# A change to a kernel

A Trainium2 kernel in raw Bass. Each change is traced through the code before it is run; then its result is given, and at the end why.

## The inputs

From the reference program:

~~~python
kernel_name = 'mk_decoder_preln_d2_seqx_r8_a07fb5'
~~~

The reference program's inputs, by name, type and shape:

~~~text
x: float32 [1, 1024, 128]
ctx_768: float32 [1, 6404, 96]
L0_attn_w_q: float32 [128, 128]
L0_attn_w_k: float32 [128, 128]
L0_attn_w_v: float32 [128, 128]
L0_attn_w_o: float32 [128, 128]
L0_xattn_wq: float32 [128, 128]
L0_xattn_bq: float32 [128]
L0_xattn_wk: float32 [96, 128]
L0_xattn_bk: float32 [128]
L0_xattn_wv: float32 [96, 128]
L0_xattn_bv: float32 [128]
L0_xattn_wo: float32 [128, 128]
L0_xattn_bo: float32 [128]
L0_ffn_rw1: float32 [128, 512]
L0_ffn_rb1: float32 [512]
L0_ffn_rw2: float32 [512, 8]
L0_ffn_rb2: float32 [8]
L0_ffn_W1: float32 [8, 128, 512]
L0_ffn_b1: float32 [8, 512]
L0_ffn_W2: float32 [8, 512, 128]
L0_ffn_b2: float32 [8, 128]
L1_attn_Wq: float32 [128, 128]
L1_attn_bq: float32 [128]
L1_attn_Wdown: float32 [128, 32]
L1_attn_bdown: float32 [32]
L1_attn_Wup: float32 [32, 256]
L1_attn_bup: float32 [256]
L1_attn_Wout: float32 [128, 128]
L1_attn_bout: float32 [128]
L1_xattn_w_q: float32 [128, 1024]
L1_xattn_w_kv: float32 [96, 2048]
L1_xattn_w_out: float32 [1024, 128]
L1_xattn_b_out: float32 [128]
L1_ffn_Wg: float32 [128, 8]
L1_ffn_bg: float32 [8]
L1_ffn_W1: float32 [8, 128, 512]
L1_ffn_W2: float32 [8, 512, 128]
L1_ffn_W3: float32 [8, 128, 512]
~~~

## The kernel

This version passes the check below. Parts that the changes do not touch are left out, as marked.

~~~python
from contextlib import ExitStack
import numpy as np
import concourse.bass as bass
from concourse import mybir
from concourse.alu_op_type import AluOpType as ALU
F32, BF16, F32R = mybir.dt.float32, mybir.dt.bfloat16, mybir.dt.float32r
ACT = mybir.ActivationFunctionType
AX = mybir.AxisListType.X
P = 128
T, D = 1024, 128
TT = T // P
HALF = 512
HALVES = T // HALF
HEADS, DH = 16, D // 16
NCTX, DC = 6404, 96
KT = -(-NCTX // P)
NPAD = KT * P
LAST_ROWS = NCTX - (KT - 1) * P
EPS = 1e-5
MASKED = -1e30
GROUP = 4
GROUPS = HEADS // GROUP
PARTS = 3
ONE_ROW = PARTS * 32
DH2 = 64
FF, FC, EXPERTS = 512, 4, 8
LATENT = 32
class Mem:
    def __init__(self, nc, stack, prefix):
        self.nc, self.stack, self.prefix, self.sems = nc, stack, prefix, []
        stack.callback(self.zero_semaphores)
    def zero_semaphores(self):
        if self.sems:
            self.nc.clear_and_free_semaphores(self.sems)
            self.nc.all_engine_barrier()
    def sb(self, name, shape, dtype=F32):
        return self.stack.enter_context(self.nc.sbuf_tensor(f"{self.prefix}_{name}", shape, dtype))
    def sem(self, name):
        self.sems.append(self.nc.alloc_semaphore(name=f"{self.prefix}_{name}"))
        return self.sems[-1]
def chained(engine, sem):
    count = [0]
    def step(instruction):
        count[0] += 1
        instruction.then_inc(sem, 1)
        engine.wait_ge(sem, count[0])
    return step
def flat(t):
    return t.rearrange("p a b -> p (a b)")
# ... lines 50 to 77 left out
        def _(pool):
            pool.memset(power[:, :], -0.5).then_inc(power_set, 1)
            pool.wait_ge(power_set, 1)
            pool.wait_ge(var_ready, 1)
            pool.tensor_tensor(rstd[:, :], var[:, :], power[:, :], ALU.pow).then_inc(rstd_ready, 1)
        @block.tensor
        def _(pe):
            pe.wait_ge(xn_ready, 1)
            for t in range(TT):
                i = pe.transpose(PS[:, t // 4, (t % 4) * P:(t % 4 + 1) * P], xn[:, t, :], ident[:, :])
                if t % 4 == 3:
                    i.then_inc(turned, 1)
        @block.scalar
        def _(act):
            act.wait_ge(turned, 2)
            act.activation(xnT[:, HALF:T], PS[:, 1, :], ACT.Copy).then_inc(copied, 1)
def project_small_heads(nc, name, m, PS, keysT, krows, nkeys, wk, wv, qsrcT, wq, bq, kparts, qparts, Vall):
# ... lines 95 to 97 left out
    with ExitStack() as stack:
# ... lines 99 to 127 left out
        def _(act):
            for n, (kind, c, w) in enumerate(fills):
                act.wait_ge(filled, n + 1)
                if n >= 2:
                    act.wait_ge(part3, n - 1)
                    act.wait_ge(out[n % 2], 16 * PARTS * (n // 2))
                act.activation(biased[:, n % 2, 0:w], PS[:, n % 2, 0:w], ACT.Identity,
                               bias=bq if kind == "q" and bq is not None else 0.0).then_inc(biased_ok, 1)
                act.wait_ge(biased_ok, n + 1)
                act.activation(parts[:, n % 2, 0, 0:w], biased[:, n % 2, 0:w], ACT.Copy).then_inc(part1, 1)
                act.wait_ge(rest1, n + 1)
                act.activation(parts[:, n % 2, 1, 0:w], rest[:, n % 2, 0:w], ACT.Copy).then_inc(part2, 1)
# ... lines 140 to 155 left out
        def _(pool):
            pool.memset(Vall[:, 0:ntiles, :, DH:DH + 1], 1.0).then_inc(ones_set, 1)
            if nkeys % P:
                pool.wait_ge(ones_set, 1)
                pool.memset(Vall[:, ntiles - 1, :, DH:DH + 1], 0.0).then_inc(ones_set, 1)
                pool.wait_ge(ones_set, 2)
                pool.memset(Vall[0:nkeys % P, ntiles - 1, :, DH:DH + 1], 1.0).then_inc(ones_set, 1)
        @block.sync
        def _(sp):
            for n, (kind, c, w) in enumerate(fills):
                sp.wait_ge(part3, n + 1)
                dst = qparts if kind == "q" else kparts
                for j in range(PARTS):
                    sp.dma_start(dst[j, :, c:c + w], parts[:, n % 2, j, 0:w]).then_inc(out[n % 2], 16)
            for b in range(2):
                sp.wait_ge(out[b], 16 * PARTS * ((len(fills) - b + 1) // 2))
def attend_small_heads(nc, name, PS, ident, identb, ones_col, nkeys, kparts, qparts, Vall, O, causal=None):
# ... lines 173 to 175 left out
    WIDE = 4 * HALF
# ... lines 177 to 183 left out
    NMAX, NEXP = len(max_chunks), GROUP * ntiles
    def halves(kt):
        return [hf for hf in range(HALVES) if not causal or kt * P < (hf + 1) * HALF]
    last_tile = [max(kt for kt in range(ntiles) if hf in halves(kt)) for hf in range(HALVES)]
    LOADS = 2 * PARTS * PARTS
    PSf = PS[:, :, :].rearrange("p a b -> p (a b)")
    with ExitStack() as stack:
# ... lines 191 to 202 left out
        scored, exped, pv_done, out_copied, out_turned, inverted, normed = (
            m.sem("scored"), m.sem("exped"), m.sem("pv_done"), m.sem("out_copied"), m.sem("out_turned"),
            m.sem("inverted"), m.sem("normed"))
        block = stack.enter_context(nc.Block())
        ZEROS = 5
        @block.gpsimd
        def _(pool):
            pool.memset(Kst[:, :, :], 0.0).then_inc(zeroed, 1)
            pool.memset(Qst[:, :, :], 0.0).then_inc(zeroed, 1)
            pool.memset(Vst[:, :, :, :], 0.0).then_inc(zeroed, 1)
            pool.memset(prob[:, :, :], 0.0).then_inc(zeroed, 1)
            pool.wait_ge(zeroed, 4)
            pool.memset(Kst[ONE_ROW:ONE_ROW + 1, :, 0:nkeys], 1.0).then_inc(zeroed, 1)
            pool.wait_ge(zeroed, ZEROS)
            with pool.Fori(0, GROUPS) as g:
                pool.tensor_copy(Vst[:, :, :, 0:DH + 1],
                                 Vall[:, 0:ntiles, bass.ds(g * GROUP, GROUP), :]).then_inc(staged, 1)
                pool.wait_ge(pv_done, (g + 1) * ntiles)
        @block.sync
        def _(sp):
            sp.wait_ge(zeroed, ZEROS)
            def load(rows):
                for j in range(PARTS):
                    for i in range(PARTS):
                        r = 32 * j + 8 * i
                        for part, stack_, src in ((j, Kst, kparts), (i, Qst, qparts)):
                            w = npad if stack_ is Kst else T
                            sp.dma_start(stack_[r:r + DH, :, 0:w], src[part, rows, 0:w].rearrange(
                                "(h d) n -> d h n", d=DH)).then_inc(loaded, 16)
# ... lines 232 to 236 left out
        def _(pe):
            pe.wait_ge(zeroed, ZEROS)
            with pe.Fori(0, GROUPS) as g:
# ... lines 240 to 261 left out
                pe.wait_ge(staged, g + 1)
                def weigh(kt):
                    pe.wait_ge(exped, g * NEXP + GROUP * (kt + 1))
                    for hf in halves(kt):
                        for j in range(GROUP):
                            i = pe.matmul(PS[32 * j:32 * j + 32, 6 + hf, :], Vst[:, kt, j, :],
                                          prob[:, (kt % 2) * GROUP + j, hf * HALF:(hf + 1) * HALF],
                                          start=(kt == 0), stop=(kt == last_tile[hf]), tile_position=(0, 32 * j))
                    i.then_inc(pv_done, 1)
                for kt in range(ntiles):
                    for j in range(GROUP):
# ... lines 273 to 295 left out
        def _(act):
            act.wait_ge(zeroed, ZEROS)
            with act.Fori(0, GROUPS) as g:
# ... lines 299 to 302 left out
                for kt in range(ntiles):
                    for j in range(GROUP):
                        n = kt * GROUP + j
                        act.wait_ge(scored, g * NEXP + (n + 1))
                        if j == 0 and kt >= 2:
                            act.wait_ge(pv_done, g * ntiles + (kt - 1))
                        h0 = halves(kt)[0]
                        b = 2 * (n % 3)
                        act.activation(prob[:, (kt % 2) * GROUP + j, h0 * HALF:T],
                                       PSf[:, (b + h0) * HALF:(b + HALVES) * HALF], ACT.Exp,
                                       scale=scale).then_inc(exped, 1)
                act.wait_ge(pv_done, (g + 1) * ntiles)
                act.activation(heads_out[:, :], PSf[:, 6 * HALF:8 * HALF], ACT.Copy).then_inc(out_copied, 1)
        @block.vector
        def _(dve):
            with dve.Fori(0, GROUPS) as g:
                for c, (j, qt, k0, w, piece) in enumerate(max_chunks):
                    dve.wait_ge(max_scored, g * NMAX + (c + 1))
                    at = (c % 2) * WIDE
                    dve.tensor_reduce(top_piece[:, j * TT + qt, piece:piece + 1], PSf[:, at:at + w], AX,
                                      ALU.max).then_inc(max_reduced, 1)
                dve.wait_ge(max_reduced, (g + 1) * NMAX)
                dve.tensor_reduce(top[:, :], top_piece[:, :, :], AX, ALU.max).then_inc(top_ready, 1)
                for j in (2, 3):
                    dve.wait_ge(top_turned, g * GROUP + (j + 1))
# ... lines 328 to 337 left out
def attend_context_heads(nc, name, PS, ident, kparts, qparts, Vall, O):
    scale = 1.0 / float(np.sqrt(DH))
    WIDE = 4 * HALF
    CHUNK = 4
    NCH = -(-KT // CHUNK)
    NEXP = GROUP * KT
    first_items = [(j, qt, k0, min(WIDE, NCTX - k0), k0 // WIDE)
                   for j in range(GROUP) for qt in range(TT) for k0 in range(0, NCTX, WIDE)]
    FIRST_PIECES = -(-NCTX // WIDE)
    items = [(c, j, qt) for c in range(NCH) for j in range(GROUP) for qt in range(TT)]
    NMAX, NFIRST = len(items), len(first_items)
    BEHIND = 5
    PER_STEP = 8
    ORDER = ("max", 0, "max", "max", 1, "max", "half 0", "max", 2, "max", "half 1", "max", 3, "max")
    plan, taken = [], 0
    for kt in range(KT):
# ... lines 354 to 356 left out
        plan.append(items[taken - n:taken])
    left = items[taken:]
    def width(c):
        return min(CHUNK * P, NCTX - c * CHUNK * P)
    def loads_of(c, n):
        return n * ((NCH + 1 - c % 2) // 2) + (c // 2 + 1)
    PSf = PS[:, :, :].rearrange("p a b -> p (a b)")
    with ExitStack() as stack:
# ... lines 365 to 378 left out
        q_moved = m.sem("q_moved")
        scored, exped, pv_done, out_copied, out_turned, inverted, normed = (
            m.sem("scored"), m.sem("exped"), m.sem("pv_done"), m.sem("out_copied"), m.sem("out_turned"),
            m.sem("inverted"), m.sem("normed"))
        block = stack.enter_context(nc.Block())
        ZEROS = 5
        @block.gpsimd
        def _(pool):
            pool.memset(Kst[:, :, :], 0.0).then_inc(zeroed, 1)
            pool.memset(Qnext[:, :, :], 0.0).then_inc(zeroed, 1)
            pool.memset(Vst[:, :, :, :], 0.0).then_inc(zeroed, 1)
            pool.wait_ge(zeroed, 4)
            pool.memset(Kst[ONE_ROW:ONE_ROW + 1, :, 0:NCTX], 1.0).then_inc(zeroed, 1)
            pool.wait_ge(zeroed, ZEROS)
            with pool.Fori(0, GROUPS) as g:
                pool.tensor_copy(Vst[:, :, :, 0:DH + 1],
                                 Vall[:, 0:KT, bass.ds(g * GROUP, GROUP), :]).then_inc(staged, 1)
                pool.wait_ge(pv_done, (g + 1) * KT)
        @block.sync
        def _(sp):
            def load(stack_, src, rows, cols, done):
                for j in range(PARTS):
                    for i in range(PARTS):
                        r = 32 * j + 8 * i
                        part = j if stack_ is Kst else i
                        sp.dma_start(stack_[r:r + DH, :, cols], src[part, rows, cols].rearrange(
                            "(h d) n -> d h n", d=DH)).then_inc(done, 16)
# ... lines 406 to 408 left out
            with sp.Fori(0, GROUPS - 1) as g:
# ... lines 410 to 412 left out
                for c in range(NCH):
                    end = min(KT, (c + 1) * CHUNK)
                    sp.wait_ge(scored, g * NEXP + GROUP * end)
                    load(Kst, kparts, rows, slice(c * CHUNK * P, end * P), chunk_loaded[c % 2])
        @block.tensor
        def _(pe):
            LOADS = 16 * PARTS * PARTS
            def turn(n):
                pe.wait_ge(top_ready, n)
                for j in range(GROUP):
                    if j >= 2:
                        pe.wait_ge(top_negated, (n - 1) * GROUP + (j - 1))
                    for t in range(TT):
                        at = (j % 2) * T + t * P
                        i = pe.matmul(PSf[ONE_ROW:ONE_ROW + 1, at:at + P], top[:, j * TT + t:j * TT + t + 1],
                                      ident[:, :], start=True, stop=True, tile_position=(0, ONE_ROW))
                    i.then_inc(top_turned, 1)
            def group(g, last):
                done = [0]
                def take_max(item):
# ... lines 433 to 435 left out
                    if n == 0:
                        pe.wait_ge(q_loaded, (g + 2) * LOADS)
                        pe.wait_ge(normed, g + 1)
                    if j == 0 and qt == 0:
                        pe.wait_ge(chunk_loaded[c % 2], loads_of(c, g) * LOADS)
                    if n >= 2:
# ... lines 442 to 445 left out
                def score(kt, j):
                    n = kt * GROUP + j
                    if n >= 2:
                        pe.wait_ge(exped, g * NEXP + (n - 1))
                    for hf in range(HALVES):
                        i = pe.matmul(PS[:, 2 * (n % 2) + hf, :], Kst[:, j, kt * P:(kt + 1) * P],
                                      Qst[:, j, hf * HALF:(hf + 1) * HALF], start=True, stop=True)
                    i.then_inc(scored, 1)
                def weigh(kt, hf):
                    if hf == 0:
                        pe.wait_ge(exped, g * NEXP + GROUP * (kt + 1))
                    for j in range(GROUP):
                        i = pe.matmul(PS[32 * j:32 * j + 32, 4 + hf, :], Vst[:, kt, j, :],
                                      prob[:, (kt % 2) * GROUP + j, hf * HALF:(hf + 1) * HALF],
                                      start=(kt == 0), stop=(kt == KT - 1), tile_position=(0, 32 * j))
                    if hf == 1:
                        i.then_inc(pv_done, 1)
                pe.wait_ge(top_negated, (g + 1) * GROUP)
                pe.wait_ge(staged, g + 1)
                for kt in range(KT):
                    todo = [] if last else list(plan[kt])
                    for what in ORDER:
                        if what == "max":
                            if todo:
                                take_max(todo.pop(0))
                        elif isinstance(what, int):
                            score(kt, what)
                        elif kt >= 1:
                            weigh(kt - 1, int(what[-1]))
                todo = [] if last else list(left)
                for item in todo[:4]:
                    take_max(item)
                weigh(KT - 1, 0)
                weigh(KT - 1, 1)
                for item in todo[4:]:
                    take_max(item)
                if not last:
                    turn(g + 2)
                pe.wait_ge(out_copied, g + 1)
                if last:
                    pe.wait_ge(normed, g + 1)
                for t in range(TT):
# ... lines 488 to 507 left out
        def _(act):
            def move(n):
                act.wait_ge(q_loaded, n * (16 * PARTS * PARTS))
                for j in range(GROUP):
                    act.activation(Qst[:, j, :], Qnext[:, j, :], ACT.Copy).then_inc(q_moved, 1)
            def negate(n):
                act.wait_ge(q_moved, n * GROUP)
                for j in range(0, GROUP, 2):
                    act.wait_ge(top_turned, (n - 1) * GROUP + (j + 1))
                    if j >= 2:
                        act.wait_ge(top_negated, (n - 1) * GROUP + j)
                    act.activation(Qst[ONE_ROW:ONE_ROW + 1, j, :], PSf[ONE_ROW:ONE_ROW + 1, 0:T],
                                   ACT.Copy, scale=-1.0).then_inc(top_negated, 1)
            def group(g, last):
                for kt in range(KT):
                    for j in range(GROUP):
                        n = kt * GROUP + j
                        act.wait_ge(scored, g * NEXP + (n + 1))
                        if j == 0 and kt >= 2:
                            act.wait_ge(pv_done, g * KT + (kt - 1))
                        act.activation(prob[:, (kt % 2) * GROUP + j, :],
                                       PSf[:, (n % 2) * T:(n % 2 + 1) * T], ACT.Exp, scale=scale).then_inc(exped, 1)
                act.wait_ge(pv_done, (g + 1) * KT)
                act.activation(heads_out[:, :], PSf[:, 4 * HALF:6 * HALF], ACT.Copy).then_inc(out_copied, 1)
                if not last:
                    move(g + 2)
                    negate(g + 2)
# ... lines 535 to 541 left out
        def _(dve):
            def negate(n):
                dve.wait_ge(q_moved, n * GROUP)
                for j in range(1, GROUP, 2):
                    dve.wait_ge(top_turned, (n - 1) * GROUP + (j + 1))
                    dve.wait_ge(top_negated, (n - 1) * GROUP + j)
                    dve.tensor_scalar(Qst[ONE_ROW:ONE_ROW + 1, j, :], PSf[ONE_ROW:ONE_ROW + 1, T:2 * T],
                                      -1.0, None, ALU.mult).then_inc(top_negated, 1)
            def finish(g):
                dve.wait_ge(out_turned, g + 1)
                turned = PSf[:, 6 * HALF:8 * HALF].rearrange("p (t j c) -> p t j c", t=TT, j=GROUP)
                dve.reciprocal(inv[:, :, :], turned[:, :, :, DH:DH + 1].rearrange("p t j c -> p t (j c)")
                               ).then_inc(inverted, 1)
                dve.wait_ge(inverted, g + 1)
                rows = slice(g * 32, g * 32 + 32) if isinstance(g, int) else bass.ds(g * 32, 32)
                dve.tensor_tensor(O[:, :, rows].rearrange("p t (j d) -> p t j d", d=DH),
                                  turned[:, :, :, 0:DH], inv[:, :, :].unsqueeze(3).to_broadcast([P, TT, GROUP, DH]),
                                  ALU.mult).then_inc(normed, 1)
            dve.memset(Qst[:, :, :], 0.0).then_inc(zeroed, 1)
            for n, (j, qt, k0, w, piece) in enumerate(first_items):
                dve.wait_ge(first_scored, n + 1)
                at = (n % 2) * WIDE
                dve.tensor_reduce(top_piece[:, j * TT + qt, piece:piece + 1], PSf[:, at:at + w], AX,
                                  ALU.max).then_inc(first_reduced, 1)
            dve.wait_ge(first_reduced, NFIRST)
            dve.tensor_reduce(top[:, :], top_piece[:, :, 0:FIRST_PIECES], AX, ALU.max).then_inc(top_ready, 1)
            negate(1)
            dve.memset(inv[:, :, :], 1.0).then_inc(normed, 1)
            with dve.Fori(0, GROUPS - 1) as g:
                for n, (c, j, qt) in enumerate(items):
                    dve.wait_ge(max_scored, g * NMAX + (n + 1))
                    dve.tensor_reduce(top_piece[:, j * TT + qt, c:c + 1], PS[:, 6 + n % 2, 0:width(c)], AX,
                                      ALU.max).then_inc(max_reduced, 1)
                dve.wait_ge(max_reduced, (g + 1) * NMAX)
                dve.tensor_reduce(top[:, :], top_piece[:, :, :], AX, ALU.max).then_inc(top_ready, 1)
                negate(g + 2)
                finish(g)
            finish(GROUPS - 1)
def project_out(nc, name, PS, O, x, w, bias_row, ones_row, ident):
    with ExitStack() as stack:
        m = Mem(nc, stack, name)
        OT = m.sb("OT", [P, T])
# ... lines 584 to 586 left out
        def _(pe):
            for t in range(TT):
                i = pe.transpose(PS[:, t // 4, (t % 4) * P:(t % 4 + 1) * P], O[:, t, :], ident[:, :])
                if t % 4 == 3:
                    i.then_inc(turned, 1)
            pe.wait_ge(copied, 2)
            for t in range(TT):
                at = PS[:, 2 + t // 4, (t % 4) * P:(t % 4 + 1) * P]
                i = pe.matmul(at, OT[:, t * P:(t + 1) * P], w, start=True, stop=bias_row is None)
                if bias_row is not None:
                    i = pe.matmul(at, ones_row, bias_row, start=False, stop=True)
            i.then_inc(summed, 1)
        @block.scalar
        def _(act):
            for b in range(2):
                act.wait_ge(turned, b + 1)
                act.activation(OT[:, b * HALF:(b + 1) * HALF], PS[:, b, :], ACT.Copy).then_inc(copied, 1)
        @block.vector
        def _(dve):
            dve.wait_ge(summed, 1)
            dve.tensor_tensor(flat(x[:, :, :]), flat(x[:, :, :]), flat(PS[:, 2:4, :]), ALU.add).then_inc(added, 1)
def attend_over_heads(nc, name, PS, xnT, O, A, ones_row):
    HQ = DH // 2
    with ExitStack() as stack:
# ... lines 611 to 630 left out
        def _(sp):
            for dst, src in ((wq[:, :], A["mla_wq"]), (wdown[:, :], A["mla_wdown"]), (wup[:, :], A["mla_wup"]),
                             (bq[:, :], A["mla_bq"]), (bdown[:, :], A["mla_bdown"]), (trig[:, :, :, :], A["trig"])):
                sp.dma_start(dst, src).then_inc(loaded, 16)
# ... lines 635 to 666 left out
        def rope(engine, step, dst, src, a, b, done):
            cos = trig[:, 0, :, :].unsqueeze(2).to_broadcast([P, TT, HEADS, HQ])
            sin = trig[:, 1, :, :].unsqueeze(2).to_broadcast([P, TT, HEADS, HQ])
            x1, x2 = src[:, :, :, 0:HQ], src[:, :, :, HQ:DH]
            step(engine.tensor_tensor(a, x1, cos, ALU.mult))
            step(engine.tensor_tensor(b, x2, sin, ALU.mult))
            step(engine.tensor_tensor(dst[:, :, :, 0:HQ], a, b, ALU.subtract))
            step(engine.tensor_tensor(a, x1, sin, ALU.mult))
            step(engine.tensor_tensor(b, x2, cos, ALU.mult))
            engine.tensor_tensor(dst[:, :, :, HQ:DH], a, b, ALU.add).then_inc(done, 1)
# ... lines 677 to 701 left out
        def _(dve):
# ... lines 703 to 715 left out
            totr = total[:, :, :].rearrange("p t h -> p (t h)")
            step(dve.tensor_reduce(topr, rows, AX, ALU.max))
            dve.tensor_tensor(rows, rows, topr.unsqueeze(2).to_broadcast([P, TT * HEADS, HEADS]),
                              ALU.subtract).then_inc(shifted, 1)
# ... lines 720 to 723 left out
                              ALU.mult).then_inc(divided, 1)
            for n in range(TT, 2 * TT):
                dve.wait_ge(multiplied, n + 1)
                dve.tensor_reduce(O[:, n - TT, :], prod[:, n % 2, :].rearrange("p (a g) -> p a g", g=HEADS), AX,
                                  ALU.add).then_inc(reduced, 1)
def attend_wide_heads(nc, name, PS, ident, ctxT, xnT, x, O, A, ones_row):
    scale = DH2 ** -0.5
    KF = -(-NPAD // HALF)
    VF = -(-KT // 4)
    MF = -(-NCTX // HALF)
    PAIRS = HEADS // 2
    finish = [("y", k) for k in range(TT // 2)]
    prepare = [("q", hf) for hf in range(HALVES)] + [("k", 0)]
    for f in range(KF):
        prepare += [("k", f + 1)] if f + 1 < KF else []
        prepare += [("m", qt, f) for qt in range(TT)]
    first = prepare + [("next v", 0)]
    def plan_of(last):
        spread = finish + ([] if last else prepare)
        plan = []
        for kt in range(KT):
            items = [("v", f) for f in range(1, VF) if kt == max(1, 4 * f - 3)]
            if kt == 4 * VF - 3 and not last:
                items.append(("next v", 0))
            end = -(-len(spread) * (kt + 1) // STEPS)
            plan.append(items + spread[min(len(spread), -(-len(spread) * kt // STEPS)):min(len(spread), end)])
        return plan
    STEPS = KT - 1
    plans = {last: plan_of(last) for last in (False, True)}
    orders = {last: [item for items in plans[last] for item in items] for last in (False, True)}
    copies_of = {"q": 2, "k": 1, "v": 1, "next v": 1, "m": 0, "y": 0}
    def copies_to(order, i):
        return sum(copies_of[item[0]] for item in order[:i])
    NFIRST, NSIDE = len(first), len(orders[False])
    CFIRST, COPIES = copies_to(first, NFIRST), copies_to(orders[False], NSIDE)
    PSf = PS[:, :, :].rearrange("p a b -> p (a b)")
    SIDE = 6
    with ExitStack() as stack:
        m = Mem(nc, stack, name)
        kA, kB = m.sb("kA", [P, 2, NPAD], F32R), m.sb("kB", [P, 2, NPAD], F32R)
        qA, qB = m.sb("qA", [P, 2, T], F32R), m.sb("qB", [P, 2, T], F32R)
        vals = m.sb("vals", [P, 2, 4, 2 * DH2], F32R)
        wk, wq, wv = m.sb("wk", [DC, 2, P]), m.sb("wq", [P, 2, P]), m.sb("wv", [DC, 2, P])
        wo, bo, ones_col = m.sb("wo", [P, 2, D]), m.sb("bo", [1, D]), m.sb("ones_col", [P, 1])
        prob, prob_sum = m.sb("prob", [P, 2, T]), m.sb("prob_sum", [P, 2, T])
        prob_hi, prob_lo = m.sb("prob_hi", [P, 2, T], F32R), m.sb("prob_lo", [P, 2, T], F32R)
        top_piece, top = m.sb("top_piece", [P, TT, MF]), m.sb("top", [P, TT])
        head_out = flat(O[:, :, :])
        inv, scaled = m.sb("inv", [P, 2, 1]), m.sb("scaled", [P, 2, D])
        zeroed, bo_loaded = m.sem("zeroed"), m.sem("bo_loaded")
        wv_loaded = [m.sem("wv_loaded0"), m.sem("wv_loaded1")]
        w_loaded, wo_loaded = [m.sem("w_loaded0"), m.sem("w_loaded1")], [m.sem("wo_loaded0"), m.sem("wo_loaded1")]
        high_ready, low_ready, summed = m.sem("high_ready"), m.sem("low_ready"), m.sem("summed")
        side_filled, side_copied, side_freed = m.sem("side_filled"), m.sem("side_copied"), m.sem("side_freed")
        top_ready, top_turned, top_negated = m.sem("top_ready"), m.sem("top_turned"), m.sem("top_negated")
        scored, exped, pv_done, out_copied = m.sem("scored"), m.sem("exped"), m.sem("pv_done"), m.sem("out_copied")
        inverted, multiplied, added = m.sem("inverted"), m.sem("multiplied"), m.sem("added")
        bias_summed, bias_added = m.sem("bias_summed"), m.sem("bias_added")
        block = stack.enter_context(nc.Block())
        def side_base(h):
            return h * NSIDE + NFIRST
        def copies_base(h):
            return h * COPIES + CFIRST
        def buffer(u, kt):
            return (u * KT + kt) % 2
        def value_slot(item, u):
            return ((u + (item[0] == "next v")) * VF + item[1]) % 2
        @block.gpsimd
        def _(pool):
            for n, (at, value) in enumerate((
                    (kB[DH2:P, :, :].bitcast(F32), 0.0), (qB[DH2:P, :, :].bitcast(F32), 0.0),
                    (kB[DH2:DH2 + 1, :, 0:NCTX].bitcast(F32), 1.0), (ones_col[:, :], 1.0),
                    (head_out, 0.0))):
                pool.memset(at, value).then_inc(zeroed, 1)
                pool.wait_ge(zeroed, n + 1)
# ... lines 799 to 814 left out
        def _(sp):
            def load_head(head, u):
                sp.dma_start(wk[:, u, :].unsqueeze(1), A["x1_wk"][:, head, :]).then_inc(w_loaded[u], 16)
                sp.dma_start(wq[:, u, :].unsqueeze(1), A["x1_wq"][:, head, :]).then_inc(w_loaded[u], 16)
            def load_out(head, u):
                sp.dma_start(wo[:, u, :].unsqueeze(1), A["x1_wo"][:, head, :]).then_inc(wo_loaded[u], 16)
            def load_values(cols, u):
                sp.dma_start(wv[:, u, :], A["x1_wv"][:, cols]).then_inc(wv_loaded[u], 16)
# ... lines 823 to 829 left out
            used = orders[False].index(("k", KF - 1)) + 1
            values_used = orders[False].index(("v", VF - 1)) + 1
            with sp.Fori(0, PAIRS - 1) as p:
                for u in range(2):
# ... lines 834 to 842 left out
        def _(pe):
# ... lines 844 to 873 left out
            def turn(n):
                pe.wait_ge(top_ready, n)
                for t in range(TT):
                    i = pe.matmul(PSf[DH2:DH2 + 1, SIDE * HALF + t * P:SIDE * HALF + (t + 1) * P], top[:, t:t + 1],
                                  ident[:, :], start=True, stop=True, tile_position=(0, DH2))
                i.then_inc(top_turned, 1)
            def head(p, u, h, last):
                v = 1 - u
                plan, order = plans[last], orders[last]
                done = [0]
                pe.wait_ge(top_negated, h + 1)
                pe.wait_ge(wo_loaded[u], (p + 1) * 16)
                pe.wait_ge(wv_loaded[u], (p + 1) * 16)
                if not last:
                    pe.wait_ge(w_loaded[v], (p + 1 + u) * 32)
                    pe.wait_ge(wv_loaded[v], (p + 1 + u) * 16)
                def take(item):
                    if item == ("y", 0):
                        pe.wait_ge(out_copied, h + 1)
                        pe.wait_ge(summed, h * KT + 2)
                    side(item, done[0], side_base(h), v)
                    done[0] += 1
                def score(kt, hf):
                    at = PS[:, 2 * (kt % 2) + hf, :]
                    pe.matmul(at, kA[:, u, kt * P:(kt + 1) * P], qA[:, u, hf * HALF:(hf + 1) * HALF],
                              start=True, stop=False)
                    return pe.matmul(at, kB[:, u, kt * P:(kt + 1) * P], qB[:, u, hf * HALF:(hf + 1) * HALF],
                                     start=False, stop=True)
                def weigh(kt, part):
                    f, b = kt // 4, buffer(u, kt)
                    for hf in range(HALVES):
                        i = pe.matmul(PS[:, 4 + hf, :], vals[:, value_slot(("v", f), u), kt % 4, :],
                                      part[:, b, hf * HALF:(hf + 1) * HALF],
                                      start=(kt == 0 and part is prob_hi), stop=(kt == KT - 1 and part is prob_lo))
                    return i
                def weigh_high(kt):
                    pe.wait_ge(high_ready, h * KT + (kt + 1))
                    if kt == 0:
                        pe.wait_ge(out_copied, h + 1)
                        pe.wait_ge(side_freed, side_base(h))
                    elif kt % 4 == 0:
                        pe.wait_ge(side_freed, side_base(h) + (order.index(("v", kt // 4)) + 1))
                    weigh(kt, prob_hi)
                def weigh_low(kt):
                    pe.wait_ge(low_ready, h * KT + (kt + 1))
                    weigh(kt, prob_lo).then_inc(pv_done, 1)
                for kt in range(KT):
                    items = list(plan[kt])
                    if kt >= 2:
                        pe.wait_ge(exped, h * KT + (kt - 1))
                    for hf in range(HALVES):
                        i = score(kt, hf)
                        if hf == 1:
                            i.then_inc(scored, 1)
                        if items:
                            take(items.pop(0))
                    if kt >= 1:
                        weigh_high(kt - 1)
                        weigh_low(kt - 1)
                    for item in items:
                        take(item)
                weigh_high(KT - 1)
                if not last:
                    turn(h + 2)
                weigh_low(KT - 1)
            pe.wait_ge(zeroed, 5)
            pe.wait_ge(bo_loaded, 16)
            pe.wait_ge(w_loaded[0], 32)
            pe.wait_ge(wv_loaded[0], 16)
            for i, item in enumerate(first):
                side(item, i, 0, 0)
            turn(1)
            def pair(p, last):
                for u in range(2):
                    head(p, u, p * 2 + u, last and u == 1)
            with pe.Fori(0, PAIRS - 1) as p:
                pair(p, False)
            pair(PAIRS - 1, True)
            pe.wait_ge(out_copied, HEADS + 1)
            pe.wait_ge(summed, HEADS * KT + 2)
            pe.wait_ge(wo_loaded[0], (PAIRS + 1) * 16)
            for i, item in enumerate(finish):
                if i < 2:
                    pe.wait_ge(side_freed, side_base(HEADS - 1) + len(orders[True]))
# ... lines 958 to 962 left out
        def _(act):
            def side(item, i, h, v):
                if not copies_of[item[0]]:
                    return
                bank = SIDE + i % 2
# ... lines 968 to 976 left out
                else:
                    f = item[1]
                    k = min(4, KT - 4 * f)
                    if h is not None and f != 1:
                        act.wait_ge(pv_done, h * KT + (4 * f - 4 if f else 4 * VF - 4))
                    act.activation(vals[:, value_slot(item, 1 - v), 0:k, 0:DH2],
                                   PS[:, bank, 0:k * P].rearrange("p (t c) -> p t c", t=k)[:, :, 0:DH2],
                                   ACT.Copy).then_inc(side_copied, 1)
            def negate(n, v):
                act.wait_ge(top_turned, n)
                act.activation(qB[DH2:DH2 + 1, v, :], PSf[DH2:DH2 + 1, SIDE * HALF:(SIDE + 2) * HALF], ACT.Copy,
                               scale=-1.0).then_inc(top_negated, 1)
            def head(p, u, h, last):
                plan = plans[last]
                done = 0
                for kt in range(KT):
                    for item in plan[kt][:2]:
                        side(item, done, h, 1 - u)
                        done += 1
                    act.wait_ge(scored, h * KT + (kt + 1))
                    if kt >= 2:
                        act.wait_ge(pv_done, h * KT + (kt - 1))
                    at, b = PSf[:, 2 * (kt % 2) * HALF:(2 * (kt % 2) + 2) * HALF], buffer(u, kt)
                    act.activation(prob_hi[:, b, :], at, ACT.Exp, scale=scale).then_inc(high_ready, 1)
                    act.wait_ge(summed, h * KT + (kt + 1))
                    act.activation(prob[:, b, :], at, ACT.Exp, scale=scale).then_inc(exped, 1)
                    for item in plan[kt][2:]:
                        side(item, done, h, 1 - u)
                        done += 1
                if not last:
                    negate(h + 2, 1 - u)
                act.wait_ge(pv_done, (h + 1) * KT)
                act.activation(head_out, PSf[:, 4 * HALF:6 * HALF], ACT.Copy).then_inc(out_copied, 1)
            act.wait_ge(zeroed, 5)
            act.wait_ge(out_copied, 1)
            for i, item in enumerate(first):
                side(item, i, None, 0)
            negate(1, 0)
            def pair(p, last):
                for u in range(2):
                    head(p, u, p * 2 + u, last and u == 1)
            with act.Fori(0, PAIRS - 1) as p:
                pair(p, False)
            pair(PAIRS - 1, True)
        @block.vector
        def _(dve):
            def side(item, i, base, copied, outputs, v):
# ... lines 1024 to 1041 left out
                elif item[0] == "m":
                    qt, f = item[1], item[2]
                    w = min(HALF, NCTX - f * HALF)
                    dve.wait_ge(side_filled, base + (i + 1))
                    dve.tensor_reduce(top_piece[:, qt, f:f + 1], PS[:, bank, 0:w], AX, ALU.max).then_inc(side_freed, 1)
                else:
                    k = item[1]
                    y = PS[:, bank, 0:2 * (D + 1)].rearrange("p (u c) -> p u c", u=2)
                    dve.wait_ge(side_filled, base + (i + 1))
                    dve.reciprocal(inv[:, :, :], y[:, :, D:D + 1]).then_inc(inverted, 1)
                    dve.wait_ge(inverted, outputs + (k + 1))
                    dve.tensor_tensor(scaled[:, :, :], y[:, :, 0:D], inv[:, :, :].to_broadcast([P, 2, D]),
                                      ALU.mult).then_inc(side_freed, 1)
                    dve.wait_ge(side_freed, base + (i + 1))
                    dve.tensor_tensor(x[:, 2 * k:2 * k + 2, :], x[:, 2 * k:2 * k + 2, :], scaled[:, :, :],
                                      ALU.add).then_inc(added, 1)
                    dve.wait_ge(added, outputs + (k + 1))
            def maximum(freed):
                dve.wait_ge(side_freed, freed)
                dve.tensor_reduce(top[:, :], top_piece[:, :, :], AX, ALU.max).then_inc(top_ready, 1)
            dve.wait_ge(out_copied, 1)
            for i, item in enumerate(first):
                side(item, i, 0, copies_to(first, i + 1), None, 0)
            maximum(NFIRST)
            def low(h, u, kt):
                b = buffer(u, kt)
                dve.wait_ge(exped, h * KT + (kt + 1))
                dve.tensor_tensor(prob_lo[:, b, :], prob[:, b, :], prob_hi[:, b, :].bitcast(F32),
                                  ALU.subtract).then_inc(low_ready, 1)
            def pair(p, last):
                for u in range(2):
                    h = p * 2 + u
                    end = last and u == 1
                    done = 0
                    for kt in range(KT):
                        for item in plans[end][kt][:2] + [None] + plans[end][kt][2:]:
                            if item is None:
                                if kt >= 1:
                                    low(h, u, kt - 1)
                                continue
                            side(item, done, side_base(h), copies_base(h) + copies_to(orders[end], done + 1),
                                 h * len(finish), 1 - u)
                            done += 1
                    if not end:
                        maximum(side_base(h) + NSIDE)
                    low(h, u, KT - 1)
            with dve.Fori(0, PAIRS - 1) as p:
                pair(p, False)
            pair(PAIRS - 1, True)
            for i, item in enumerate(finish):
                side(item, i, side_base(HEADS - 1) + len(orders[True]), None, HEADS * len(finish), 1)
            dve.wait_ge(bias_summed, 1)
            dve.tensor_tensor(flat(x[:, :, :]), flat(x[:, :, :]), flat(PS[:, 0:2, :]), ALU.add).then_inc(bias_added, 1)
def experts(nc, name, PS, ident, xn, xnT, x, A, ones_row, second):
    W = 3
    with ExitStack() as stack:
        m = Mem(nc, stack, name)
        bias_g = m.sb("bias_g", [1, EXPERTS])
        wg = m.sb("wg", [P, FC, EXPERTS])
        if not second:
            rw1, rb1 = m.sb("rw1", [P, FF]), m.sb("rb1", [P, FC])
            b1, b2 = m.sb("b1", [P, 2, FC]), m.sb("b2", [1, EXPERTS, D])
# ... lines 1104 to 1122 left out
        FILLS = FC * HALVES
# ... lines 1124 to 1133 left out
            def load(e, u):
                sp.dma_start(w1[:, u, :].unsqueeze(1), A[name + "_w1"][:, e, :]).then_inc(w_loaded[u], 16)
                sp.dma_start(w2[:, u, :, :].unsqueeze(1), A[name + "_w2"][:, e, :, :]).then_inc(w_loaded[u], 16)
                if second:
                    sp.dma_start(w3[:, u, :].unsqueeze(1), A[name + "_w3"][:, e, :]).then_inc(w_loaded[u], 16)
                else:
                    sp.dma_start(b1[:, u, :].unsqueeze(1), A[name + "_b1"][:, e, :]).then_inc(w_loaded[u], 16)
# ... lines 1141 to 1147 left out
        def _(pool):
            for e in range(EXPERTS):
                pool.memset(order[:, :, e:e + 1], float(EXPERTS - e)).then_inc(order_set, 1)
        @block.tensor
        def _(pe):
            pe.wait_ge(small, 16 * n_small)
            if not second:
                for n in range(FILLS):
                    c, hf = n // HALVES, n % HALVES
# ... lines 1157 to 1169 left out
            with pe.Fori(0, EXPERTS // 2) as i2:
                for u in range(2):
# ... lines 1172 to 1192 left out
                    for t in range(TT):
                        at = PS[:, 4 + t // 4, (t % 4) * P:(t % 4 + 1) * P]
                        for c in range(FC):
                            i = pe.matmul(at, hid[:, c, t * P:(t + 1) * P], w2[:, u, c, :], start=(c == 0),
                                          stop=second and c == FC - 1)
                        if not second:
                            i = pe.matmul(at, ones_row, b2[:, bass.ds(e, 1), :].rearrange("k a n -> k (a n)"),
                                          start=False, stop=True)
# ... lines 1201 to 1203 left out
        def _(act):
            if not second:
                act.wait_ge(small, 16 * n_small)
                for n in range(FILLS):
# ... lines 1208 to 1213 left out
            with act.Fori(0, EXPERTS // 2) as i2:
                for u in range(2):
                    e = i2 * 2 + u
                    if not second:
                        act.wait_ge(w_loaded[u], (i2 + 1) * (16 * W))
                    if second:
# ... lines 1220 to 1232 left out
        def _(dve):
            step = chained(dve, chain)
            full = [P, TT, EXPERTS]
            def wide(a):
                return a[:, :].unsqueeze(2).to_broadcast(full)
# ... lines 1238 to 1240 left out
            for top, hot in ((m1, hot1), (m2, hot2)):
                step(dve.tensor_reduce(top[:, :], sc[:, :, :], AX, ALU.max))
                step(dve.tensor_tensor(key[:, :, :], sc[:, :, :], wide(top), ALU.is_equal))
                step(dve.tensor_tensor(key[:, :, :], key[:, :, :], order[:, :, :], ALU.mult))
                step(dve.tensor_reduce(kmax[:, :], key[:, :, :], AX, ALU.max))
                step(dve.tensor_tensor(hot[:, :, :], order[:, :, :], wide(kmax), ALU.is_equal))
                if hot is hot1:
# ... lines 1248 to 1282 left out
def decoder(nc, A, out):
    with ExitStack() as stack:
        m = Mem(nc, stack, "k")
        PS = stack.enter_context(nc.psum_tensor("PS", [P, 8, HALF], F32))
        x, xn, xnT = m.sb("x", [P, TT, D]), m.sb("xn", [P, TT, D]), m.sb("xnT", [P, T])
        O = m.sb("O", [P, TT, D])
# ... lines 1289 to 1292 left out
        kparts = nc.dram_tensor("kparts", (PARTS, P, NPAD), BF16, kind="Internal").ap()
        qparts = nc.dram_tensor("qparts", (PARTS, P, T), BF16, kind="Internal").ap()
        kparts0 = nc.dram_tensor("kparts0", (PARTS, P, T), BF16, kind="Internal").ap()
        qparts0 = nc.dram_tensor("qparts0", (PARTS, P, T), BF16, kind="Internal").ap()
# ... lines 1297 to 1306 left out
                def _(sp):
                    sp.dma_start(x[:, :, :], A["x"].rearrange("(t p) d -> p t d", p=P)).then_inc(loaded, 16)
                    sp.dma_start(w[:, :, :], A["self_w"]).then_inc(loaded, 16)
                    sp.dma_start(ctxT[:, :], A["ctxT"]).then_inc(loaded, 16)
                    sp.wait_ge(loaded, 48)
# ... lines 1312 to 1343 left out
                def _(sp):
                    for dst, src in ((w[:, :, :], "x0_w"), (wkv[:, :, :], "x0_wkv"), (bq[:, :], "x0_bq"),
                                     (bo[:, :], "x0_bo")):
                        sp.dma_start(dst, A[src]).then_inc(loaded, 16)
                    sp.wait_ge(loaded, 64)
# ... lines 1349 to 1364 left out
                def _(sp):
                    sp.dma_start(wout[:, :], A["mla_wout"]).then_inc(loaded, 16)
                    sp.dma_start(bout[:, :], A["mla_bout"]).then_inc(loaded, 16)
                    sp.wait_ge(loaded, 32)
# ... lines 1369 to 1374 left out
        with ExitStack() as s1:
            b = Mem(nc, s1, "end")
            stored = b.sem("stored")
            block = s1.enter_context(nc.Block())
            @block.sync
            def _(sp):
                sp.dma_start(out.rearrange("o (t p) d -> p (o t) d", p=P), x[:, :, :]).then_inc(stored, 16)
                sp.wait_ge(stored, 16)
def layouts(i):
    def arr(n):
        return np.asarray(i[n])
    def rows(a, c):
        return a.reshape(c, P, -1).transpose(1, 0, 2)
# ... lines 1388 to 1393 left out
    def twice(w):
        w = w.reshape(w.shape[0], HEADS, DH2)
        return np.concatenate([np.concatenate([w, w], axis=2), z((w.shape[0], 1, 2 * DH2), np.float32)], axis=1)
# ... lines 1397 to 1421 left out
def kernel(**inputs):
# ... lines 1423 to 1426 left out
    for name, a in layouts(inputs).items():
        a = np.ascontiguousarray(a)
        arrays[f"in_{name}"] = a
        A[name] = nc.dram_tensor(f"in_{name}", a.shape, mybir.dt.from_np(a.dtype), kind="ExternalInput").ap()
    out = nc.dram_tensor("out_x", (1, T, D), F32, kind="ExternalOutput").ap()
# ... lines 1432 to 1435 left out
~~~

## The check

Each version is built for the chip and then run in the instruction-level simulator with its race detector on. The run must end, and the outputs must be finite and agree with the reference within bounds. A version can fail by a data race, a semaphore race, a deadlock, NaN or inf, wrong values, a read of memory that it has not written, or a refusal by the build. The simulator fills memory that was never written with NaN and refuses most reads of bytes that still belong to an earlier tile. The race detector takes semaphore waits and drains, with what follows from them, as order. Queue order serves between TensorE's matmuls and transposes, except in the row-tile case below; on another engine it does not order a compute instruction's write after an earlier compute instruction's read, whatever the distance. It also counts as data races, when nothing orders them, two engines on one PSUM bank and 32-partition quadrant, reads included; two matmuls from different row tiles of one tiling mode into one bank and quadrant; and two Pool instructions in which different Q7 cores both read or both write the same 16 partitions, the cores being counted from each operand's start partition. A wait on an engine's compute instruction covers its earlier compute instructions. Most reads of SBUF or PSUM bytes last written under another tensor's name are refused, padding included.

## Change 1, to the kernel above

~~~diff
--- before.py
+++ after.py
@@ -742,8 +742,8 @@
         spread = finish + ([] if last else prepare)
         plan = []
         for kt in range(KT):
-            items = [("v", f) for f in range(1, VF) if kt == max(1, 4 * f - 3)]
-            if kt == 4 * VF - 3 and not last:
+            items = [("v", f) for f in range(1, VF) if kt == 4 * f - 2]
+            if kt == 4 * VF - 2 and not last:
                 items.append(("next v", 0))
             end = -(-len(spread) * (kt + 1) // STEPS)
             plan.append(items + spread[min(len(spread), -(-len(spread) * kt // STEPS)):min(len(spread), end)])
@@ -774,6 +774,7 @@
         wv_loaded = [m.sem("wv_loaded0"), m.sem("wv_loaded1")]
         w_loaded, wo_loaded = [m.sem("w_loaded0"), m.sem("w_loaded1")], [m.sem("wo_loaded0"), m.sem("wo_loaded1")]
         high_ready, low_ready, summed = m.sem("high_ready"), m.sem("low_ready"), m.sem("summed")
+        high_used = m.sem("high_used")
         side_filled, side_copied, side_freed = m.sem("side_filled"), m.sem("side_copied"), m.sem("side_freed")
         top_ready, top_turned, top_negated = m.sem("top_ready"), m.sem("top_turned"), m.sem("top_negated")
         scored, exped, pv_done, out_copied = m.sem("scored"), m.sem("exped"), m.sem("pv_done"), m.sem("out_copied")
@@ -913,7 +914,7 @@
                         pe.wait_ge(side_freed, side_base(h))
                     elif kt % 4 == 0:
                         pe.wait_ge(side_freed, side_base(h) + (order.index(("v", kt // 4)) + 1))
-                    weigh(kt, prob_hi)
+                    weigh(kt, prob_hi).then_inc(high_used, 1)
                 def weigh_low(kt):
                     pe.wait_ge(low_ready, h * KT + (kt + 1))
                     weigh(kt, prob_lo).then_inc(pv_done, 1)
@@ -929,10 +930,12 @@
                             take(items.pop(0))
                     if kt >= 1:
                         weigh_high(kt - 1)
-                        weigh_low(kt - 1)
                     for item in items:
                         take(item)
+                    if kt >= 2:
+                        weigh_low(kt - 2)
                 weigh_high(KT - 1)
+                weigh_low(KT - 2)
                 if not last:
                     turn(h + 2)
                 weigh_low(KT - 1)
@@ -995,7 +998,7 @@
                         done += 1
                     act.wait_ge(scored, h * KT + (kt + 1))
                     if kt >= 2:
-                        act.wait_ge(pv_done, h * KT + (kt - 1))
+                        act.wait_ge(high_used, h * KT + (kt - 1))
                     at, b = PSf[:, 2 * (kt % 2) * HALF:(2 * (kt % 2) + 2) * HALF], buffer(u, kt)
                     act.activation(prob_hi[:, b, :], at, ACT.Exp, scale=scale).then_inc(high_ready, 1)
                     act.wait_ge(summed, h * KT + (kt + 1))
@@ -1066,6 +1069,8 @@
             def low(h, u, kt):
                 b = buffer(u, kt)
                 dve.wait_ge(exped, h * KT + (kt + 1))
+                if kt >= 2:
+                    dve.wait_ge(pv_done, h * KT + (kt - 1))
                 dve.tensor_tensor(prob_lo[:, b, :], prob[:, b, :], prob_hi[:, b, :].bitcast(F32),
                                   ALU.subtract).then_inc(low_ready, 1)
             def pair(p, last):
@@ -1074,7 +1079,8 @@
                     end = last and u == 1
                     done = 0
                     for kt in range(KT):
-                        for item in plans[end][kt][:2] + [None] + plans[end][kt][2:]:
+                        items = plans[end][kt]
+                        for item in items[:2] + [None] + items[2:]:
                             if item is None:
                                 if kt >= 1:
                                     low(h, u, kt - 1)
~~~

### Trace

1. The diff, hunk by hunk, all in `attend_wide_heads`.
- Hunk 1: the `("v", f)` fill moves from kt = 4f-3 to 4f-2, and `("next v", 0)` from 4·VF-3 to 4·VF-2. It touches `plan`, `orders`, the `vals` slots and side banks 6 and 7.
- Hunk 2: new semaphore `high_used`.
- Hunk 3: the last matmul of `weigh(kt, prob_hi)` increments `high_used`.
- Hunk 4: `weigh_low` runs two tiles behind, after the remaining items; `weigh_low(KT - 2)` is added after the loop. It touches `pv_done`, `low_ready`, banks 4 and 5.
- Hunk 5: ScalarE's wait before writing `prob_hi` changes from `pv_done` to `high_used`.
- Hunk 6: `low` on VectorE gains a `pv_done` wait for kt >= 2.
- Hunk 7: a local name `items`.

The bodies of `side` on TensorE and parts of it on ScalarE and VectorE, the Pool loop that increments `summed`, and the SP loop are left out.

2. Constants. KT = ceil(6404/128) = 51, NPAD = 6528, KF = 13, VF = 13, STEPS = 50. `("v", 12)` now sits at kt = 46 and `("next v", 0)` at 4·13-2 = 50, the last trip, so every item is still planned. `spread` has 4 + 2 + 1 + 12 + 13·8 = 123 items over kt 0..49; `plan[50]` holds only `("next v", 0)`. `NSIDE`, `COPIES`, `used` and `values_used` are derived from `orders` and follow the move. Hunk 7 iterates the same list.

3. Counts. Per head `weigh_high` runs for 0..49 in the loop and 50 after it: 51 increments of `high_used`. `weigh_low` runs for 0..48 in the loop, then 49 and 50: 51 increments of `pv_done`. Both match the bases `h * KT`.

4. PSUM flags on banks 4 and 5. `start` is set on high(0), issued on trip 1, before low(0) on trip 2. `stop` is on low(50), still issued last. The Trainium skill, "PSUM — Partial Sum Buffer", states that matmuls start and complete in program order, so the interleaved sums land in one group. High(0) keeps `pe.wait_ge(out_copied, h + 1)`, which covers the previous head's copy-out.

5. Is a `vals` slot overwritten while a delayed `weigh_low` reads it? The copy for `("v", f)` replaces group f-2 and waits `act.wait_ge(pv_done, h * KT + (4 * f - 4 ...))`, meaning low(4f-5), the last tile of group f-2, is complete. For f = 2 that is `pv_done` >= 4, low(3), issued at the end of trip 5; the fill comes on trip 6. For `next v` it is 48, low(47), issued on trip 49, before the fill on trip 50. For f = 1 there is no wait; its slot last held the previous head's group 12, and the fill matmul on trip 2 follows that head's low(50) on TensorE. The copy's wait on the fill is in the left-out lines 968 to 976.

6. Can the new order deadlock? On trip kt TensorE's `weigh_low(kt - 2)` needs `low_ready` >= kt-1, from VectorE's low(kt-2) on its trip kt-1. That needs `exped` >= kt-1 and `pv_done` >= kt-3, which is low(kt-4), issued on TensorE's trip kt-2. ScalarE on trip kt needs `high_used` >= kt-1, high(kt-2), issued on TensorE's trip kt-1. At the tail `weigh_low(49)` needs VectorE's low(49) on trip 50, behind the side step of `next v`, whose copy needs low(47). `low(h, u, 50)` needs `pv_done` >= 49, low(48), issued at the end of trip 50. Each printed wait points backwards.

7. `prob_lo`, write after read. VectorE's low(kt) overwrites the buffer TensorE read in low(kt-2); the new `dve.wait_ge(pv_done, h * KT + (kt - 1))` covers it. For kt = 1, `exped` comes from ScalarE after its `pv_done` >= (h)·KT wait at the end of the previous head, which closes the head boundary.

8. `prob_hi`, write after read. It has two readers: TensorE in `weigh(kt, prob_hi)` and VectorE in `dve.tensor_tensor(prob_lo[...], prob[:, b, :], prob_hi[:, b, :].bitcast(F32), ...)`. The removed wait `pv_done` >= kt-1 meant low(kt-2) on TensorE was complete, which followed `low_ready` >= kt-1, and so covered both readers. `high_used` >= kt-1 covers TensorE's read only. Does another wait before the write of tile kt cover VectorE's low(kt-2)?

9. ScalarE's waits before `act.activation(prob_hi[:, b, :], ...)` on trip kt: `scored` >= kt+1, `high_used` >= kt-1, and those of the first two side items. `scored` >= kt+1 follows TensorE's score(kt, 1). Before it TensorE issued `weigh_low(kt - 3)` at the end of trip kt-1, with `low_ready` >= kt-2, which covers low(kt-3), the other buffer. Low(kt-2) is awaited only at the end of trip kt.

10. An indirect path exists through side items. VectorE runs low(kt-2) on its trip kt-1 between `items[:2]` and `items[2:]`. If `plan[kt-1]` has a third item and TensorE waits on `side_freed` for it before score(kt, 1), the wait would cover low(kt-2). With two side banks, item i reuses the bank of item i-2; those waits are left out. Only one take precedes score(kt, 1), the first item of trip kt, whose bank was last used by the second-last item of trip kt-1. That item is past `items[:2]` only when the trip has four items.

11. By hand, head 0: ceil(123·k/50) gives 0, 3, 5, 8, so trips 0, 1, 2 take `spread[0:3]`, `[3:5]`, `[5:8]`. Trip 1 now has two items, `("y", 3)` and `("q", 0)`, both before low(0) on VectorE. Trip 2 on ScalarE handles `("v", 1)` and `("q", 1)` first; their fills are TensorE's first two takes on trip 2, whose bank predecessors are the two trip-1 items, both earlier than low(0) in VectorE's queue. So the write of `prob_hi[:, 0, :]` for kt = 2 follows nothing that follows VectorE's read of `prob_hi[:, 0, :]` in low(0). High(0) needs only `high_ready` >= 1. The `summed` wait stands after this write, so it cannot order it.

12. The last head confirms the gap without side items: `spread` is the 4 `y` items at kt 0, 12, 25, 37, so most trips are empty and only `scored` and `high_used` stand before the write. The write of `prob[:, b, :]` has the same exposure to low(kt-2) unless the left-out Pool loop orders it through `summed`. The Trainium skill, "Trainium Architecture — The Big Picture", states that engines synchronise only through semaphores.

13. Weighing. The build should accept the change: no new operand, one more semaphore. No wait cycle appears in the printed lines, and `high_used` has one incrementing engine. The missing order between VectorE's read of `prob_hi` in low(kt-2) and ScalarE's write for tile kt is structural and should be met at kt = 2 of head 0. Wrong values could follow from it, but the detector should report the data race first.

Verdict before the run: it fails with a data race (chance of passing: 5 in 100).

### Result

The version failed with a data race.

~~~text
RaceCondition: Single-core race (core 0)
WRITE(att2_prob_hi) without proper synchronization with prior op READ(att2_prob_hi) which is DVE instruction #1841, but this WRITE is only synchronized with DVE instructions through #1840.
Prior Instruction I-18606 : DVE TensorTensor wait:S[att2_exped]>=R[DVE_tmp_18603] out=[dt.float32r@att2_prob_lo_set:[[2048, 128], [1, 1024]]] in=[dt.float32@att2_prob_set:[[2048, 128], [1, 1024]], dt.float32@att2_prob_hi_set:[[2048, 128], [1, 1024]]] op=AluOpType.subtract  update:S[att2_low_ready]++1
Current Instruction I-16724 : ACT Activation wait:S[att2_high_used]>=R[Activation_tmp_16692] out=[dt.float32r@att2_prob_hi_set:[[2048, 128], [1, 1024]]] in=[dt.float32@PS_set:[[4096, 128], [1, 1024]], 0, 0.125, 0] func=ActivationFunctionType.Exp  update:S[att2_high_ready]++1
~~~

## Trying a fix

Steps 8 and 9 found it: WRITE is ScalarE's `att2_prob_hi` Exp behind `att2_high_used`; READ is VectorE's subtract, #1841, while the write is synchronized only through #1840. ScalarE needs `low_ready` >= `h * KT + (kt - 1)` beside `high_used`, which also protects `prob`.

~~~diff
--- before.py
+++ after.py
@@ -1000,4 +1000,5 @@
                     if kt >= 2:
                         act.wait_ge(high_used, h * KT + (kt - 1))
+                        act.wait_ge(low_ready, h * KT + (kt - 1))
                     at, b = PSf[:, 2 * (kt % 2) * HALF:(2 * (kt % 2) + 2) * HALF], buffer(u, kt)
                     act.activation(prob_hi[:, b, :], at, ACT.Exp, scale=scale).then_inc(high_ready, 1)
~~~

The added count means low(kt-2) is complete, so both readers of the reused `prob_hi` buffer are finished. VectorE runs low(kt-2) on trip kt-1, after ScalarE's `exped` from trip kt-2 and TensorE's low(kt-4), so the wait points backwards and should not deadlock. The head boundary keeps its `pv_done` wait. The remaining risk is a second fault in the moved fills or the left-out side waits; the printed counts agree. Chance of passing: 88 in 100.

The patched version passed the check.

The simulator accepts the patched version; it was not run on a chip. The patch cures the fault and keeps change 1's delayed `weigh_low`. It gives up only ScalarE running ahead of VectorE's low(kt-2). The forecast's "so both readers" is not due to the added count alone: `low_ready` covers VectorE's read, and the kept `high_used` covers TensorE's. The forecast that no deadlock follows rested on the printed waits; the left-out `side` waits, which it named as a risk, could not be read. No hunk was tested alone.

## Why change 1 failed

The rule comes from the message: a write must be synchronised with every earlier read of the same bytes by another engine. In the passing kernel `pv_done` gave this for both readers, because `weigh_low(kt - 2)` had first waited for VectorE's `low_ready`. The Trainium skill, "Trainium Architecture — The Big Picture", calls unsynchronised access by two engines a real hazard, so a chip could form `prob_lo` from overwritten values (not run).

The trace in hindsight. The verdict was right. Step 8 named VectorE as the reader left uncovered, and steps 9 to 11 argued that `scored` and the side items do not cover it at kt = 2. Step 11 is false in "High(0) needs only `high_ready` >= 1": for kt = 0 it also waits on `out_copied` >= h + 1 and `side_freed` >= `side_base(h)`, neither of which follows low(0). Its reason "The `summed` wait stands after this write" holds only for the wait of trip 2: the `summed` wait of trip 1 stands before the write in ScalarE's queue, and what it covers depends on left-out lines. The message shows that it does not cover the read. Steps 5, 10 and 11 rested on left-out `side` waits, and steps 1 and 12 on a guess that Pool increments `summed`. Step 6 could check only the printed waits for a cycle; the patched version keeps that order, adds one wait and ends, which settles the doubt in the simulator.

To carry over. When a wait before overwriting a reused buffer is swapped for an earlier semaphore, list every engine that reads the buffer and check that each read is still covered by some wait before the write, directly or through a chain, since the old one may have covered a second reader through a chain of waits.
